# A change to a kernel

A Trainium2 kernel in raw Bass. Each change is traced through the code before it is run; then its result is given, and at the end why.

## The inputs

From the reference program:

~~~python
kernel_name = 'mk_perceiver_d2_seqx_r4_09e98b'
~~~

The reference program's inputs, by name, type and shape:

~~~text
x: float32 [8, 64, 256]
ctx_1024: float32 [8, 1024, 256]
fside_Bx16xSxS2_0: float32 [8, 16, 64, 1024]
L0_xattn_Wq: float32 [256, 256]
L0_xattn_Wk: float32 [256, 256]
L0_xattn_Wv: float32 [256, 256]
L0_xattn_Wo: float32 [256, 256]
L0_xattn_W1: float32 [1024, 256]
L0_xattn_b1: float32 [1024]
L0_xattn_W2: float32 [256, 1024]
L0_xattn_b2: float32 [256]
L0_xattn_g1: float32 [256]
L0_xattn_be1: float32 [256]
L0_xattn_g2: float32 [256]
L0_xattn_be2: float32 [256]
L0_attn_Ww: float32 [256, 256]
L0_attn_Wr: float32 [256, 256]
L0_attn_decay: float32 [4]
L0_attn_log_alpha: float32 [4]
L0_ffn_Wg: float32 [8, 256, 1024]
L0_ffn_Wu: float32 [8, 256, 1024]
L0_ffn_Wd: float32 [8, 1024, 256]
L1_xattn_Wq: float32 [256, 1024]
L1_xattn_Wkv: float32 [256, 2048]
L1_xattn_Wout: float32 [1024, 256]
L1_xattn_bout: float32 [256]
L1_attn_W_qkv: float32 [768, 256]
L1_attn_W_proj: float32 [256, 256]
L1_attn_b_proj: float32 [256]
L1_attn_ln_gamma: float32 [256]
L1_attn_ln_beta: float32 [256]
L1_attn_spatial_centers: float32 [256, 2]
L1_ffn_Wr: float32 [8, 256]
L1_ffn_br: float32 [8]
L1_ffn_W1: float32 [8, 1024, 256]
L1_ffn_b1: float32 [8, 1024]
L1_ffn_W2: float32 [8, 256, 1024]
L1_ffn_b2: float32 [8, 256]
~~~

## The kernel

This version passes the check below. Parts that the changes do not touch are left out, as marked.

~~~python
import numpy as np
import concourse.bass as bass
from concourse import mybir
from concourse.alu_op_type import AluOpType as ALU
F32 = mybir.dt.float32
F32R = mybir.dt.float32r
ACT = mybir.ActivationFunctionType
AX = mybir.AxisListType
P = 128
B, S, D = 8, 64, 256
TOK = B * S
NT = TOK // P
KC = D // P
KEYS = 1024
KT = KEYS // P
H, DK = 16, 16
FF, FC = 1024, 8
NEXP = 8
MH, MD = 4, 64
LEVELS = 6
XH, XD = 16, 64
GRP, GI = 8, 8
GM = KEYS // S
EPS = 1e-5
BIG = 1e30
def const_layout():
    p = np.arange(P)[:, None]
    c = np.arange(P)[None, :]
    c8 = np.arange(8)[None, :]
    i, j = c, p
    same = (i // S) == (j // S)
    parts = {
# ... lines 33 to 36 left out
        "half2": ((p % 32) // DK == np.arange(2)[None, :]),
        "group": np.where(p % GI == c % GI, 0.0, -BIG),
        "upper": same & (i > j),
        "dist": np.where(same & (i > j), i - j, 0),
        "low0": same & (p % 2 == 1) & (c == p - 1),
        "first": np.broadcast_to(8.0 - c8, (P, 8)),
        "rowsel": np.concatenate([np.broadcast_to(p == e, (P, P)) for e in range(NEXP)], 1),
    }
    for k in range(LEVELS):
        s = 2 ** k
        parts[f"up{k}"] = (i // (2 * s) == j // (2 * s)) & (i // s % 2 == 1) & (j // s % 2 == 0)
    at, where, cols = 0, {}, []
    for name, a in parts.items():
# ... lines 50 to 54 left out
CONST_AT, CONST = const_layout()
NVEC = 8
V_B2, V_G2, V_BE2, V_BOUT, V_BPROJ, V_LNG, V_LNB, V_RBR = range(NVEC)
TILES = [("V", n) for n in range(4)] + [("T", u, g) for u in range(6) for g in range(2)]
TILES += [("K", n) for n in range(4)] + [("T", u, g) for u in (6, 7) for g in range(2)]
def tile_bank(*tile):
    return 4 + TILES.index(tile) % 3
class Chain:
    def __init__(self, eng, sem):
        self.eng, self.sem, self.base, self.n = eng, sem, 0, 0
    def add(self, ins):
        self.n += 1
        return ins.then_inc(self.sem, 1)
    def sync(self):
        self.eng.wait_ge(self.sem, self.base + self.n)
    def step(self, ins):
        self.add(ins)
        self.sync()
    def enter(self, i, per):
        self.before, self.per = self.base + self.n, per
        self.base, self.n = i * per + self.before, 0
    def leave(self, times):
        assert self.n == self.per, self.n
        self.base, self.n = self.before + times * self.per, 0
def perceiver(nc, A, out):
    sems = {}
    def sem(name):
        if name not in sems:
            sems[name] = nc.alloc_semaphore(name)
        return sems[name]
    def sb(name, *shape):
        return nc.alloc_sbuf_tensor(name, [P, *shape], F32)
    consts = sb("consts", CONST.shape[1])
    x_tok = sb("x_tok", NT, D)
    xn_tok = sb("xn_tok", NT, D)
    y_tok = sb("y_tok", NT, D)
    tmp_tok = sb("tmp_tok", NT, D)
    xnT = sb("xnT", KC, TOK)
# ... lines 93 to 96 left out
    hT = sb("hT", FC, TOK)
    xnT_h = nc.alloc_sbuf_tensor("xnT_h", [P, KC, TOK], F32R)
    xnT_l = nc.alloc_sbuf_tensor("xnT_l", [P, KC, TOK], F32R)
    arena_base = nc.sbuf_base
    arena = sb("arena", 36000)
    PS = nc.alloc_psum_tensor("PS", [P, 8, 512], F32)
    def C(name):
        a, b = CONST_AT[name]
        return consts[:, a:b]
    class Carve:
        def __init__(self, at=0):
            self.at = at
        def __call__(self, *shape):
            n = int(np.prod(shape))
            v = arena[:, self.at:self.at + n]
            self.at += n
            assert self.at <= 36000, self.at
            if len(shape) == 1:
                return v
            names = "abcd"[:len(shape)]
            return v.rearrange(f"p ({' '.join(names)}) -> p {' '.join(names)}",
                               **{k: s for k, s in zip(names[1:], shape[1:])})
    def carve_r(carve, name, *shape):
        t = nc.alloc_sbuf_tensor_at(name, [P, *shape], F32R, offset=arena_base + 4 * carve.at)
        carve.at += int(np.prod(shape))
        assert carve.at <= 36000, carve.at
        return t
    def wide(ap):
        return ap.bitcast(F32)
    def bank(n, k=1):
        return PS[:, n:n + k, :].rearrange("p a b -> p (a b)")
    def bcast(ap, axis, shape):
        return ap.unsqueeze(axis).to_broadcast([ap.shape[0], *shape])
    def settle(eng, name):
        eng.sem_inc(sem(f"waited_{name}"), 1)
    stats = small[:, 0:24].rearrange("p (t s) -> p t s", t=NT)
    mv = small[:, 24:32].rearrange("p (t s) -> p t s", t=NT)
    var_eps, std, rstd = small[:, 32:36], small[:, 36:40], small[:, 40:44]
    zero8 = small[:, 64:64 + P]
# ... lines 136 to 142 left out
    ca.at = after_w
# ... lines 144 to 159 left out
    MT, IT, T, TT, CT, X = (cb(MH, NT, P) for _ in range(6))
# ... lines 161 to 164 left out
    CW = 6 * P
# ... lines 166 to 172 left out
    U = cd(KC, XH, TOK)
# ... lines 174 to 183 left out
    ve = ce(NT, D)
    Ze = ce(NT, H, S)
    Pz = ce(NT, H, P)
    PzT = ce(2, H, P)
    mxe, rse, rie = ce(NT, H), ce(NT, H), ce(NT, H)
    cf = Carve()
    wf1 = [cf(KC, FF) for _ in range(2)]
    wf2 = [cf(FC, D) for _ in range(2)]
    bf1 = [cf(FC) for _ in range(2)]
    wrt, b2f = cf(KC, NEXP), cf(D)
    rel = cf(2, TOK)
    logit, eq8, oh8 = cf(NT, NEXP), cf(NT, NEXP), cf(NT, NEXP)
    top = cf(NT)
    ohT = cf(TOK)
    chosen = cf(NEXP, TOK)
    def ln_dve(dve, ch, k, src, dst):
        for t in range(NT):
            ch.add(dve.bn_stats(stats[:, t, :], src[:, t, :]))
        ch.sync()
        for t in range(NT):
            ch.add(dve.bn_aggr(mv[:, t, :], stats[:, t, :]))
        ch.sync()
        dve.tensor_scalar_add(var_eps, mv[:, :, 1], EPS).then_inc(sem("ln_var"), 1)
        dve.wait_ge(sem("ln_std"), k)
        ch.step(dve.reciprocal(rstd, std))
        for t in range(NT):
            last = dve.tensor_scalar(dst[:, t, :], src[:, t, :], mv[:, t, 0:1], rstd[:, t:t + 1],
                                     ALU.subtract, ALU.mult)
            if t < NT - 1:
                ch.add(last)
        return last
    def ln_act(act, k):
        act.wait_ge(sem("ln_var"), k)
        act.activation(std, var_eps, ACT.Sqrt).then_inc(sem("ln_std"), 1)
    def tr_pe(pe, k, src, b0=0):
        pe.wait_ge(sem("tr_src"), k)
        for kc in range(KC):
            for t in range(NT):
                last = pe.transpose(PS[:, b0 + kc, t * P:(t + 1) * P],
                                    src[:, t, kc * P:(kc + 1) * P], C("ident"))
            last.then_inc(sem("tr_ps"), 1)
    def tr_dve(dve, k, dst, b0=0, affine=None):
        dve.wait_ge(sem("tr_ps"), 2 * k - 1)
        if affine:
            dve.tensor_scalar(dst[:, 0], bank(b0), cols[:, 0:1], cols[:, 2:3], ALU.mult,
                              ALU.add).then_inc(sem("tr_sb"), 1)
        else:
            dve.tensor_copy(dst[:, 0], bank(b0)).then_inc(sem("tr_sb"), 1)
    def tr_act(act, k, dst, b0=0, affine=None):
        act.wait_ge(sem("tr_ps"), 2 * k)
        if affine:
            act.activation(dst[:, 1], bank(b0 + 1), ACT.Identity, scale=cols[:, 1:2],
                           bias=cols[:, 3:4]).then_inc(sem("tr_sb"), 1)
        else:
            act.copy(dst[:, 1], bank(b0 + 1)).then_inc(sem("tr_sb"), 1)
    def split_act(act, k, b0=0):
        act.wait_ge(sem("tr_ps"), 2 * k)
        for kc in range(KC):
            act.copy(xnT_h[:, kc], bank(b0 + kc)).then_inc(sem("tr_h"), 1)
    def split_dve(dve, n, b0=0):
        for kc in range(KC):
            dve.wait_ge(sem("tr_h"), 2 * n + kc - 1)
            dve.tensor_tensor(xnT_l[:, kc], bank(b0 + kc), wide(xnT_h[:, kc]), ALU.subtract)\
               .then_inc(sem("tr_l"), 1)
    def mm3(pe, out, a, b, start=True, stop=True):
        pe.matmul(out, a[0], b[0], start=start, stop=False)
        pe.matmul(out, a[0], b[1], start=False, stop=False)
        return pe.matmul(out, a[1], b[0], start=False, stop=stop)
    def tok_mm(pe, lhsT, rhs, b0, s, n=D):
        kk = lhsT.shape[1]
        for t in range(NT):
            for k in range(kk):
                last = pe.matmul(PS[:, b0 + t // 2, (t % 2) * D:(t % 2) * D + n],
                                 lhsT[:, k, t * P:(t + 1) * P], rhs[:, k, 0:n],
                                 start=k == 0, stop=k == kk - 1)
            if t % 2:
                last.then_inc(s, 1)
    def two(ap, i):
        return ap[:, 2 * i:2 * i + 2, :].rearrange("p a b -> p (a b)")
    def vec(i):
        return bcast(vecs[:, i, :], 1, (2, D))
    def pair(ap, i):
        return ap[:, 2 * i:2 * i + 2, :]
    def bankpair(b):
        return PS[:, b, :].rearrange("p (a b) -> p a b", a=2)
    with nc.Block() as block:
        @block.sync
        def _(sp):
            sp.dma_start(x_tok[:], A["x"].rearrange("(t p) d -> p t d", p=P)).then_inc(sem("in_x"), 16)
            sp.dma_start(consts[:], A["consts"]).then_inc(sem("in_const"), 16)
            def w_in(dst, src, s):
                sp.dma_start(dst, src.rearrange("(k p) n -> p k n", p=P)).then_inc(sem(s), 16)
# ... lines 276 to 297 left out
            with sp.Fori(0, NEXP // 2) as i:
                for e2 in range(2):
                    sp.wait_ge(sem("c_wl"), i * 16 + 8 * e2 + 8)
                    settle(sp, "sp")
                    sp.dma_start(stage[e2], A["wall"][bass.ds(i * 2 + e2, 1)].rearrange("a p c n -> p (a c) n"))\
                      .then_inc(sem(f"c_w{e2}"), 16)
            sp.wait_ge(sem("x_tok"), 3)
            w_in(wq1, A["wq1"], "in_wq1")
            w_in(wkT1, A["wkT1"], "in_wk1")
            w_in(wv1, A["wv1"], "in_wvo1")
            w_in(wo1, A["wo1"], "in_wvo1")
            with sp.Fori(0, B) as b:
# ... lines 310 to 315 left out
                sp.dma_start(ctxG, A["ctxG"][bass.ds(b, 1)].rearrange("a p g n -> p (a g) n"))\
                  .then_inc(sem("d_ctxG"), 16)
            sp.wait_ge(sem("x_tok"), 4)
            w_in(wqkv, A["wqkv"], "in_wqkv")
            w_in(wproj, A["wproj"], "in_wproj")
            sp.wait_ge(sem("x_tok"), 5)
            w_in(wrt, A["wrt"], "in_wrt")
            sp.dma_start(b2f[0:NEXP], A["b2f"]).then_inc(sem("in_wrt"), 16)
            with sp.Fori(0, NEXP // 2) as i:
                for e2 in range(2):
                    sp.wait_ge(sem(f"f_wfree{e2}"), i + 1)
                    settle(sp, "sp")
                    e = bass.ds(i * 2 + e2, 1)
                    for dst, src in ((wf1, "w1f"), (wf2, "w2f")):
                        sp.dma_start(dst[e2], A[src][e].rearrange("a (k p) n -> p (a k) n", p=P))\
                          .then_inc(sem(f"f_w{e2}"), 16)
                    sp.dma_start(bf1[e2], A["b1f"][e].rearrange("a p n -> (a p) n"))\
                      .then_inc(sem(f"f_w{e2}"), 16)
            sp.wait_ge(sem("x_tok"), 6)
            sp.dma_start(out.rearrange("(t p) d -> p t d", p=P), x_tok[:]).then_inc(sem("stored"), 16)
            sp.wait_ge(sem("stored"), 16)
        @block.tensor
        def _(pe):
            pe.sem_inc(sem("a_tps"), 16)
            for e2 in range(2):
                pe.sem_inc(sem(f"f_wfree{e2}"), 1)
            pe.sem_inc(sem("d_sim"), 1)
            pe.sem_inc(sem("d_w"), 1)
            pe.sem_inc(sem("c_dn"), 4)
            pe.sem_inc(sem("f_dn"), 4)
            pe.wait_ge(sem("in_const"), 16)
            tr_pe(pe, 1, xn_tok)
            pe.wait_ge(sem("in_wq0"), 16)
            pe.wait_ge(sem("tr_sb"), 2)
            for mo in range(KC):
                for ki in range(KC):
                    last = pe.matmul(bank(2 + mo), wq0[:, ki, mo * P:(mo + 1) * P], xnT[:, ki],
                                     start=ki == 0, stop=ki == KC - 1)
                last.then_inc(sem("a_qps"), 1)
            def tile_free(b, *tile, keys=True):
                at = TILES.index(tile)
                back = 3
                while not keys and TILES[at - back][0] == "K":
                    back += 3
                old, ob = TILES[at - back], b if at >= back else b - 1
                if old[0] == "V":
                    pe.wait_ge(sem("a_vev"), ob * 4 + old[1] + 1)
                elif old[0] == "K":
                    pe.wait_ge(sem("a_kl"), (ob + 1) * 4 + old[1] + 1)
                else:
                    pe.wait_ge(sem(f"a_tev{old[2]}"), ob * 8 + old[1] + 3)
            def keys(b, free=lambda n: None):
                pe.wait_ge(sem("a_cl"), b * 2 + 3)
                for n in range(4):
                    free(n)
                    for ki in range(KC):
                        w, c = slice((n // 2) * P, (n // 2 + 1) * P), slice((n % 2) * 512, (n % 2 + 1) * 512)
                        last = mm3(pe, bank(tile_bank("K", n)), (wk_h[:, ki, w], wk_l[:, ki, w]),
                                   (ctx_h[:, ki, c], ctx_l[:, ki, c]), ki == 0, ki == KC - 1)
                    last.then_inc(sem("a_kps"), 1)
            def weighted(b, kc):
                for g in range(2):
                    pe.wait_ge(sem(f"a_tev{g}"), b * 8 + 4 * kc + 6)
                pe.wait_ge(sem("a_ot"), b * 2 + kc + 1)
                for kt in range(KT):
                    for j in range(4):
# ... lines 382 to 390 left out
                def scores(u):
                    if u % 4 == 0:
                        pe.wait_ge(sem("a_kl"), b * 4 + (2 if u < 4 else 4))
                        pe.wait_ge(sem("a_qz"), b * 4 + (2 if u < 4 else 4))
                    pe.wait_ge(sem("a_z"), b * 8 + u + 1)
                    kc, j = u // 4, u % 4
                    q = [t[:, kc, 2 * j:2 * j + 2, :].rearrange("p a b -> p (a b)") for t in (qz_h, qz_l)]
                    for half in range(2):
                        c = slice(half * 512, (half + 1) * 512)
                        last = mm3(pe, bank(2 * (u % 2) + half), q, (kT_h[:, kc, c], kT_l[:, kc, c]))
                    last.then_inc(sem("a_s"), 1)
                def transposes(u):
                    pe.wait_ge(sem("a_exp"), b * 8 + u + 1)
                    for g in range(2):
                        tile_free(b, "T", u, g, keys=not last_batch)
                        n = tile_bank("T", u, g)
                        for c in range(4):
                            last = pe.transpose(PS[:, n, c * P:(c + 1) * P],
                                                ring[:, u, (4 * g + c) * P:(4 * g + c + 1) * P], C("ident"))
                        last.then_inc(sem("a_tps"), 1)
# ... lines 411 to 435 left out
            def first_free(n):
                if n == 3:
                    pe.wait_ge(sem("a_kl"), 1)
# ... lines 439 to 517 left out
                def down(s):
                    pe.wait_ge(sem("c_hl"), i * 16 + s + 1)
                    for t in range(NT):
                        tk = slice(t * P, (t + 1) * P)
                        last = mm3(pe, PS[:, 4 + t, 0:D], (h_h[:, s % 4, tk], h_l[:, s % 4, tk]),
                                   (w_h[:, s % 4, 4 * P:], w_l[:, s % 4, 4 * P:]), False, False)
                    last.then_inc(sem("c_dn"), 1)
# ... lines 525 to 545 left out
            def q_mm(c):
                if c >= 2:
                    pe.wait_ge(sem("d_qa"), c - 1)
                    pe.wait_ge(sem("d_qd"), c - 1)
                for ki in range(KC):
                    last = pe.matmul(bank(c % 2), wq1[:, ki, c * P:(c + 1) * P], xnT[:, ki],
                                     start=ki == 0, stop=ki == KC - 1)
                last.then_inc(sem("d_q"), 1)
# ... lines 554 to 645 left out
            pe.wait_ge(sem("in_wrt"), 32)
            for t in range(NT):
                for ki in range(KC):
                    last = pe.matmul(PS[:, 2, t * NEXP:(t + 1) * NEXP], xnT[:, ki, t * P:(t + 1) * P],
                                     wrt[:, ki, :], start=ki == 0, stop=ki == KC - 1)
            last.then_inc(sem("f_log"), 1)
            pe.wait_ge(sem("f_oh"), 1)
            for t in range(NT):
                last = pe.transpose(PS[0:NEXP, 3, t * P:(t + 1) * P], oh8[:, t, :], C("ident"))
            last.then_inc(sem("f_oht"), 1)
            pe.wait_ge(sem("f_ohs"), 1)
            for e in range(NEXP):
                if e >= 2:
                    pe.wait_ge(sem("f_ch"), e - 1)
                a, _ = CONST_AT["rowsel"]
                pe.matmul(bank(e % 2), consts[0:NEXP, a + e * P:a + (e + 1) * P], ohT[0:NEXP],
                          start=True, stop=True).then_inc(sem("f_sel"), 1)
            pe.wait_ge(sem("f_ch"), NEXP)
            for t in range(NT):
                pe.matmul(PS[:, 4 + t, 0:D], ohT[0:NEXP, t * P:(t + 1) * P], b2f[0:NEXP],
                          start=True, stop=False)
            with pe.Fori(0, NEXP // 2) as i:
                def down(s):
                    pe.wait_ge(sem("f_hd"), i * 16 + s + 5)
                    for t in range(NT):
                        last = pe.matmul(PS[:, 4 + t, 0:D], hT[:, s % 4, t * P:(t + 1) * P],
                                         wf2[s // 8][:, s % 8, :], start=False, stop=False)
                    last.then_inc(sem("f_dn"), 1)
                    if s % 8 == 7:
                        pe.drain().then_inc(sem(f"f_wfree{s // 8}"), 1)
                for s in range(16):
                    e2, c = s // 8, s % 8
                    if c == 0:
                        pe.wait_ge(sem(f"f_w{e2}"), i * 48 + 48)
                    pe.wait_ge(sem("f_hd"), i * 16 + s + 1)
                    for ki in range(KC):
                        last = pe.matmul(bank(s % 4), wf1[e2][:, ki, c * P:(c + 1) * P], xnT[:, ki],
                                         start=ki == 0, stop=ki == KC - 1)
                    last.then_inc(sem("f_up"), 1)
                    if s >= 2:
                        down(s - 2)
                down(14)
                down(15)
            for t in range(NT):
                last = pe.matmul(PS[:, 4 + t, 0:D], zero8[0:NEXP], b2f[0:NEXP], start=False, stop=True)
            last.then_inc(sem("f_done"), 1)
        @block.scalar
        def _(act):
            act.sem_inc(sem("a_tev1"), 2)
            ln_act(act, 1)
            tr_act(act, 1, xnT)
# ... lines 697 to 699 left out
            for mo in range(KC):
                act.wait_ge(sem("a_qsb"), mo + 1)
                act.copy(q_h[:, mo], qT0[:, mo]).then_inc(sem("a_qh"), 1)
            act.wait_ge(sem("in_wkv0"), 32)
            act.copy(wk_h[:], wk0).then_inc(sem("a_wkvh"), 1)
            act.copy(wv_h[:], wv0).then_inc(sem("a_wkvh"), 1)
            def context(b, ki):
                act.wait_ge(sem("a_ctx_in"), b * 16 + 16)
                act.copy(ctx_h[:, ki], ctxT0[:, ki]).then_inc(sem("a_ch"), 1)
            def keys(b):
                for n in range(4):
                    act.wait_ge(sem("a_kps"), b * 4 + n + 1)
                    act.copy(kT_h[:, n // 2, (n % 2) * 512:(n % 2 + 1) * 512], bank(tile_bank("K", n)))\
                       .then_inc(sem("a_kh"), 1)
            def batch(b, last_batch=False):
                def exps(u):
                    act.wait_ge(sem("a_z"), b * 8 + u + 3)
                    act.activation(ring[:, u, :], ring[:, u, :], ACT.Exp, bias=nmax0[:, u:u + 1], scale=-1.0,
                                   accum_out=rsum0[:, u:u + 1]).then_inc(sem("a_exp"), 1)
                def evac(u):
                    act.wait_ge(sem("a_tps"), b * 16 + 2 * u + 18)
                    act.copy(pT[:, u % 4, 4:8, :].rearrange("p a b -> p (a b)"), bank(tile_bank("T", u, 1)))\
                       .then_inc(sem("a_tev1"), 1)
# ... lines 723 to 782 left out
            def weights(i, s):
                if s % 8 == 0:
                    act.wait_ge(sem(f"c_w{s // 8 % 2}"), (i + s // 16) * 16 + 16)
                act.wait_ge(sem("c_dn"), i * 16 + s + 1)
                act.copy(w_h[:, s % 4, :], stage[s // 8 % 2][:, s % 8, :]).then_inc(sem("c_wh"), 1)
            def experts(i, last_two=False):
                for s in range(16):
                    act.wait_ge(sem("c_g"), i * 16 + s + 1)
                    act.activation(sg[:, s % 2, :], bank(s % 2), ACT.Silu).then_inc(sem("c_sg"), 1)
                    if not (last_two and s >= 14):
                        weights(i, s + 2)
                    act.wait_ge(sem("c_hd"), i * 16 + s + 3)
                    act.wait_ge(sem("c_dn"), i * 16 + s + 1)
                    act.copy(h_h[:, s % 4, :], hm[:, s % 2, :]).then_inc(sem("c_hh"), 1)
# ... lines 797 to 804 left out
            for c in range(FC):
# ... lines 806 to 812 left out
                for h2 in range(2):
                    act.wait_ge(sem("d_u1"), 2 * c + h2 + 1)
                    act.copy(U[:, 1, 2 * c + h2, :], bank(3 + 2 * h2)).then_inc(sem("d_ue1"), 1)
            with act.Fori(0, B) as b:
                for hf in range(2):
                    act.wait_ge(sem("d_z"), b * 2 + hf + 1)
                    act.activation(Z[:, hf], Z[:, hf], ACT.Exp).then_inc(sem("d_e"), 1)
                for hf in range(2):
                    act.wait_ge(sem("d_t"), b * 2 + hf + 1)
                    act.copy(PTx[:, hf].rearrange("p a b -> p (a b)"), bank(2 + hf)).then_inc(sem("d_te"), 1)
                for hf in range(2):
                    act.wait_ge(sem("d_w"), b * 4 + hf * 2 + 3)
# ... lines 825 to 827 left out
            for c in range(FC):
                act.wait_ge(sem("d_o"), c + 1)
                act.copy(hT[:, c, :], bank(c % 2)).then_inc(sem("d_oe"), 1)
            ln_act(act, 7)
            tr_act(act, 8, xnT)
# ... lines 833 to 835 left out
            for i in range(2):
                act.wait_ge(sem("e_v"), i + 1)
                act.copy(two(ve, i), bank(6 + i)).then_inc(sem("e_qsb"), 1)
            for n in range(2 * NT):
                act.wait_ge(sem("e_z"), n + 1)
# ... lines 841 to 844 left out
                act.copy(PzT[:, n // 4 % 2, 4 * (n % 4):4 * (n % 4) + 4, :].rearrange("p a b -> p (a b)"),
                         bank(n % 4)).then_inc(sem("e_te"), 1)
            tr_act(act, 9, aT)
            ln_act(act, 8)
            ln_act(act, 9)
            tr_act(act, 10, xnT)
            act.wait_ge(sem("f_oht"), 1)
            act.copy(ohT[0:NEXP], PS[0:NEXP, 3, :]).then_inc(sem("f_ohs"), 1)
            for e in range(NEXP):
                act.wait_ge(sem("f_sel"), e + 1)
                act.copy(chosen[:, e, :], bank(e % 2)).then_inc(sem("f_ch"), 1)
            with act.Fori(0, NEXP // 2) as i:
                for s in range(16):
                    if s % 8 == 0:
                        act.wait_ge(sem(f"f_w{s // 8}"), i * 48 + 48)
                    act.wait_ge(sem("f_up"), i * 16 + s + 1)
                    act.wait_ge(sem("f_hd"), i * 16 + s + 3)
                    act.activation(rel[:, s % 2, :], bank(s % 4), ACT.Relu, bias=bf1[s // 8][:, s % 8:s % 8 + 1])\
                       .then_inc(sem("f_rel"), 1)
        @block.vector
        def _(dve):
            ch = Chain(dve, sem("dve_own"))
            dve.sem_inc(sem("a_z"), 2)
            dve.sem_inc(sem("a_tev0"), 2)
            dve.sem_inc(sem("a_ot"), 1)
            dve.sem_inc(sem("c_hd"), 2)
            dve.sem_inc(sem("a_cl"), 1)
            dve.sem_inc(sem("c_wl"), 16)
            dve.sem_inc(sem("f_hd"), 4)
            dve.memset(zero8, 0.0).then_inc(sem("c_zero"), 1)
            dve.wait_ge(sem("in_x"), 16)
            ln_dve(dve, ch, 1, x_tok, xn_tok).then_inc(sem("tr_src"), 1)
            tr_dve(dve, 1, xnT)
            def context(b, ki):
                dve.wait_ge(sem("a_ch"), b * 2 + ki + 1)
                dve.tensor_tensor(ctx_l[:, ki], ctxT0[:, ki], wide(ctx_h[:, ki]), ALU.subtract)\
                   .then_inc(sem("a_cl"), 1)
            def keys(b, also=lambda n: None):
                for n in range(4):
                    c = slice((n % 2) * 512, (n % 2 + 1) * 512)
                    dve.wait_ge(sem("a_kh"), b * 4 + n + 1)
                    dve.tensor_tensor(kT_l[:, n // 2, c], bank(tile_bank("K", n)), wide(kT_h[:, n // 2, c]),
                                      ALU.subtract).then_inc(sem("a_kl"), 1)
                    also(n)
            def queries(b, n):
                part, z = ((q_h, qz_h), (q_l, qz_l))[n % 2]
                dve.tensor_tensor(z[:, n // 2], bcast(wide(part[:, n // 2, bass.ds(b * S, S)]), 1, (8, S)),
                                  bcast(C("head8"), 2, (8, S)), ALU.mult).then_inc(sem("a_qz"), 1)
            def inverse(b, kc):
                dve.wait_ge(sem("a_exp"), b * 8 + 4 * kc + 4)
                ch.step(dve.reciprocal(rinv0, rsum0[:, 4 * kc:4 * kc + 4]))
                dve.tensor_tensor(rdiag, bcast(rinv0, 2, (4, 32)), bcast(C("pair32"), 1, (4, 32)),
                                  ALU.mult).then_inc(sem("a_rl"), 1)
            def outputs(b, kc):
                dve.wait_ge(sem("a_pv"), b * 2 + kc + 1)
                ch.step(dve.tensor_scalar(osel, PS[:, 7, 0:S], C("half2")[:, 0:1], None, ALU.mult))
                ch.step(dve.scalar_tensor_tensor(osel2, PS[:, 7, S:2 * S], C("half2")[:, 1:2], osel,
                                                 ALU.mult, ALU.add))
                dve.tensor_tensor(aT[:, kc, bass.ds(b * S, S)], osel2, PS[:, 7, P:P + S], ALU.mult)\
                   .then_inc(sem("a_ot"), 1)
            def batch(b, first=False, last_batch=False):
                def scores(u):
                    dve.wait_ge(sem("a_s"), b * 8 + u + 1)
                    dve.wait_ge(sem(f"a_bias_in{u}"), b * 16 + 16)
                    if not last_batch:
                        settle(dve, "dve")
                    dve.tensor_tensor_reduce(out=ring[:, u, :], in0=bank(2 * (u % 2), 2), in1=ring[:, u, :],
                                             scale=-1.0, scalar=3e38, op0=ALU.add, op1=ALU.min,
                                             accum_out=nmax0[:, u:u + 1]).then_inc(sem("a_z"), 1)
                def evac(u):
                    dve.wait_ge(sem("a_tps"), b * 16 + 2 * u + 17)
                    dve.tensor_copy(pT[:, u % 4, 0:4, :].rearrange("p a b -> p (a b)"), bank(tile_bank("T", u, 0)))\
                       .then_inc(sem("a_tev0"), 1)
# ... lines 918 to 975 left out
            dve.tensor_tensor(x_tok[:], x_tok[:], y_tok[:], ALU.add).then_inc(sem("x_tok"), 1)
            dve.wait_ge(sem("x_tok"), 1)
# ... lines 978 to 1010 left out
                ch.add(dve.tensor_tensor(T[:, h], tiles(C("ident")), T[:, h], ALU.subtract))
                ch.step(dve.tensor_tensor(TT[:, h], MT[:, h], tiles(C("up0")), ALU.mult))
                ch.step(dve.tensor_tensor(TT[:, h], tiles(C("ident")), TT[:, h], ALU.subtract))
# ... lines 1014 to 1041 left out
            dve.sem_inc(sem("x_tok"), 1)
            ln_dve(dve, ch, 5, x_tok, xn_tok).then_inc(sem("tr_src"), 1)
            def weights(i, s):
                dve.wait_ge(sem("c_wh"), i * 16 + s + 1)
                dve.tensor_tensor(w_l[:, s % 4, :], stage[s // 8 % 2][:, s % 8, :], wide(w_h[:, s % 4, :]),
                                  ALU.subtract).then_inc(sem("c_wl"), 1)
            def experts(i, last_two=False):
                for s in range(16):
                    dve.wait_ge(sem("c_sg"), i * 16 + s + 1)
                    dve.wait_ge(sem("c_u"), i * 16 + s + 1)
                    dve.tensor_tensor(hm[:, s % 2, :], bank(2 + s % 2), sg[:, s % 2, :], ALU.mult)\
                       .then_inc(sem("c_hd"), 1)
                    if not (last_two and s >= 14):
                        weights(i, s + 2)
                    dve.wait_ge(sem("c_hh"), i * 16 + s + 1)
                    dve.tensor_tensor(h_l[:, s % 4, :], hm[:, s % 2, :], wide(h_h[:, s % 4, :]), ALU.subtract)\
                       .then_inc(sem("c_hl"), 1)
# ... lines 1059 to 1068 left out
            dve.sem_inc(sem("x_tok"), 1)
# ... lines 1070 to 1118 left out
            dve.sem_inc(sem("x_tok"), 1)
# ... lines 1120 to 1159 left out
            dve.sem_inc(sem("x_tok"), 1)
            ln_dve(dve, ch, 9, x_tok, xn_tok).then_inc(sem("tr_src"), 1)
            tr_dve(dve, 10, xnT)
            dve.wait_ge(sem("f_log"), 1)
            router_b = bcast(vecs[:, V_RBR, 0:NEXP], 1, (NT, NEXP))
            ch.step(dve.tensor_tensor(logit, PS[:, 2, 0:NT * NEXP].rearrange("p (t e) -> p t e", t=NT), router_b,
                                      ALU.add))
            ch.step(dve.reduce_max(top, logit, axis=AX.X))
            ch.step(dve.tensor_tensor(eq8, logit, bcast(top, 2, (NT, NEXP)), ALU.is_equal))
            ch.step(dve.tensor_tensor(eq8, eq8, bcast(C("first"), 1, (NT, NEXP)), ALU.mult))
            ch.step(dve.reduce_max(top, eq8, axis=AX.X))
            dve.tensor_tensor(oh8, eq8, bcast(top, 2, (NT, NEXP)), ALU.is_equal).then_inc(sem("f_oh"), 1)
            dve.wait_ge(sem("f_ch"), NEXP)
            with dve.Fori(0, NEXP // 2) as i:
                for s in range(16):
                    dve.wait_ge(sem("f_rel"), i * 16 + s + 1)
                    dve.wait_ge(sem("f_dn"), i * 16 + s + 1)
                    dve.tensor_tensor(hT[:, s % 4, :], rel[:, s % 2, :],
                                      chosen[:, bass.ds(i * 2 + s // 8, 1), :].rearrange("p a n -> p (a n)"), ALU.mult)\
                       .then_inc(sem("f_hd"), 1)
            dve.wait_ge(sem("f_done"), 1)
            for t in range(NT):
                ch.add(dve.tensor_tensor(x_tok[:, t, :], PS[:, 4 + t, 0:D], x_tok[:, t, :], ALU.add))
            ch.sync()
            dve.sem_inc(sem("x_tok"), 1)
def kernel(**inputs):
    import concourse.bacc as bacc
    from concourse.bass_utils import run_bass_kernel_spmd as run
    a = {k: np.asarray(v) for k, v in inputs.items()}
    t = lambda k: np.ascontiguousarray(a[k].T)
    ctx = a["ctx_1024"]
    cols = np.concatenate([
        a["L0_xattn_g1"].reshape(KC, P).T, a["L0_xattn_be1"].reshape(KC, P).T,
        a["L0_xattn_b1"].reshape(FC, P).T,
        np.broadcast_to(a["L0_attn_decay"], (P, MH)), np.broadcast_to(a["L0_attn_log_alpha"], (P, MH))], 1)
    vecs = np.zeros((NVEC, D), np.float32)
    for i, k in enumerate(["L0_xattn_b2", "L0_xattn_g2", "L0_xattn_be2", "L1_xattn_bout", "L1_attn_b_proj",
                           "L1_attn_ln_gamma", "L1_attn_ln_beta"]):
        vecs[i] = a[k]
    vecs[V_RBR, :NEXP] = a["L1_ffn_br"]
    arrays = {
        "x": a["x"].reshape(TOK, D), "bias": a["fside_Bx16xSxS2_0"], "consts": CONST,
        "ctxT": ctx.transpose(0, 2, 1),
        "ctxG": ctx.reshape(B, GM, GRP, GI, D).transpose(0, 1, 3, 2, 4).reshape(B, P, GRP, D),
        "wq0": t("L0_xattn_Wq"), "wk0": t("L0_xattn_Wk"), "wv0": t("L0_xattn_Wv"), "wo0": t("L0_xattn_Wo"),
        "w1_0": t("L0_xattn_W1"), "w2_0": t("L0_xattn_W2"), "ww": t("L0_attn_Ww"), "wr": t("L0_attn_Wr"),
        "wall": np.concatenate(
            [a[k].reshape(NEXP, KC, P, FC, P).transpose(0, 2, 3, 1, 4).reshape(NEXP, P, FC, KC * P)
             for k in ("L0_ffn_Wg", "L0_ffn_Wu")]
            + [a["L0_ffn_Wd"].reshape(NEXP, FC, P, D).transpose(0, 2, 1, 3)], 3),
        "wq1": a["L1_xattn_Wq"], "wkT1": a["L1_xattn_Wkv"][:, :XH * XD].T, "wv1": a["L1_xattn_Wkv"][:, XH * XD:],
        "wo1": a["L1_xattn_Wout"], "wqkv": t("L1_attn_W_qkv"), "wproj": t("L1_attn_W_proj"),
        "wrt": t("L1_ffn_Wr"), "b2f": a["L1_ffn_b2"],
        "w1f": a["L1_ffn_W1"].transpose(0, 2, 1), "w2f": a["L1_ffn_W2"].transpose(0, 2, 1),
        "b1f": a["L1_ffn_b1"].reshape(NEXP, FC, P).transpose(0, 2, 1),
        "cols": cols, "vecs": vecs,
    }
    nc = bacc.Bacc("TRN2", target_bir_lowering=False, num_devices=1)
    A, sent = {}, {}
    for k, v in arrays.items():
        v = np.ascontiguousarray(v)
        sent[f"in_{k}"] = v
        A[k] = nc.dram_tensor(f"in_{k}", v.shape, mybir.dt.from_np(v.dtype), kind="ExternalInput").ap()
    out = nc.dram_tensor("out", (TOK, D), F32, kind="ExternalOutput").ap()
    perceiver(nc, A, out)
    r = run(nc, [sent], core_ids=[0])
    return r.results[0]["out"].reshape(B, S, D)
~~~

## The check

Each version is built for the chip and then run in the instruction-level simulator with its race detector on. The run must end, and the outputs must be finite and agree with the reference within bounds. A version can fail by a data race, a semaphore race, a deadlock, NaN or inf, wrong values, a read of memory that it has not written, or a refusal by the build. The simulator fills memory that was never written with NaN and refuses most reads of bytes that still belong to an earlier tile.

## Change 1, to the kernel above

~~~diff
--- before.py
+++ after.py
@@ -16,6 +16,8 @@
 H, DK = 16, 16
 FF, FC = 1024, 8
 NEXP = 8
+NB = NT + NEXP - 1
+ROW1 = KC * FF + FC * D + FC
 MH, MD = 4, 64
 LEVELS = 6
 XH, XD = 16, 64
@@ -40,7 +42,15 @@
         "dist": np.where(same & (i > j), i - j, 0),
         "low0": same & (p % 2 == 1) & (c == p - 1),
         "first": np.broadcast_to(8.0 - c8, (P, 8)),
-        "rowsel": np.concatenate([np.broadcast_to(p == e, (P, P)) for e in range(NEXP)], 1),
+        "ones": np.ones((P, P)),
+        "earlier": (p < c),
+        "column": np.broadcast_to(c, (P, P)),
+        "row": p,
+        "full": np.broadcast_to(P * np.arange(NT), (P, NT)),
+        "before": np.broadcast_to((P * (c8.T > c8)).reshape(1, -1), (P, NEXP * NEXP)),
+        "upto": np.broadcast_to((P * (c8.T >= c8)).reshape(1, -1), (P, NEXP * NEXP)),
+        "block": np.broadcast_to(P * np.arange(NB), (P, NB)),
+        "slot": p + P * np.arange(NB),
     }
     for k in range(LEVELS):
         s = 2 ** k
@@ -187,15 +197,29 @@
     PzT = ce(2, H, P)
     mxe, rse, rie = ce(NT, H), ce(NT, H), ce(NT, H)
     cf = Carve()
-    wf1 = [cf(KC, FF) for _ in range(2)]
-    wf2 = [cf(FC, D) for _ in range(2)]
-    bf1 = [cf(FC) for _ in range(2)]
+    wblk = cf(3, ROW1)
+    wf1 = [wblk[:, j, 0:KC * FF].rearrange("p (k n) -> p k n", k=KC) for j in range(3)]
+    wf2 = [wblk[:, j, KC * FF:KC * FF + FC * D].rearrange("p (k n) -> p k n", k=FC) for j in range(3)]
+    bf1 = [wblk[:, j, KC * FF + FC * D:] for j in range(3)]
     wrt, b2f = cf(KC, NEXP), cf(D)
-    rel = cf(2, TOK)
     logit, eq8, oh8 = cf(NT, NEXP), cf(NT, NEXP), cf(NT, NEXP)
     top = cf(NT)
-    ohT = cf(TOK)
-    chosen = cf(NEXP, TOK)
+    ohT8 = cf(TOK)
+    over, blocks8 = cf(NEXP, NT), cf(NEXP)
+    ends3, ends, starts3, starts = cf(NEXP, NEXP), cf(NEXP), cf(NEXP, NEXP), cf(NEXP)
+    ended, owner, owner_row = cf(NB, NEXP), cf(NB), cf(NB)
+    place3, place = cf(NT, NEXP), cf(NT)
+    rel_place = cf(NB, NT)
+    placed = cf(NT, P)
+    placeT = cf(TOK)
+    xg = cf(KC, P)
+    hb = cf(FC, P)
+    xn_h, xn_l = carve_r(cf, "xn_h", NT, D), carve_r(cf, "xn_l", NT, D)
+    pick = carve_r(cf, "pick", 3, NT, P)
+    pickT = carve_r(cf, "pickT", 3, TOK)
+    yb_h, yb_l = carve_r(cf, "yb_h", D), carve_r(cf, "yb_l", D)
+    rows = nc.alloc_sbuf_tensor_at("rows", [P, NB], mybir.dt.int32, offset=arena_base + 4 * cf.at)
+    cf(NB)
     def ln_dve(dve, ch, k, src, dst):
         for t in range(NT):
             ch.add(dve.bn_stats(stats[:, t, :], src[:, t, :]))
@@ -321,28 +345,24 @@
             sp.wait_ge(sem("x_tok"), 5)
             w_in(wrt, A["wrt"], "in_wrt")
             sp.dma_start(b2f[0:NEXP], A["b2f"]).then_inc(sem("in_wrt"), 16)
-            with sp.Fori(0, NEXP // 2) as i:
-                for e2 in range(2):
-                    sp.wait_ge(sem(f"f_wfree{e2}"), i + 1)
-                    settle(sp, "sp")
-                    e = bass.ds(i * 2 + e2, 1)
-                    for dst, src in ((wf1, "w1f"), (wf2, "w2f")):
-                        sp.dma_start(dst[e2], A[src][e].rearrange("a (k p) n -> p (a k) n", p=P))\
-                          .then_inc(sem(f"f_w{e2}"), 16)
-                    sp.dma_start(bf1[e2], A["b1f"][e].rearrange("a p n -> (a p) n"))\
-                      .then_inc(sem(f"f_w{e2}"), 16)
             sp.wait_ge(sem("x_tok"), 6)
             sp.dma_start(out.rearrange("(t p) d -> p t d", p=P), x_tok[:]).then_inc(sem("stored"), 16)
             sp.wait_ge(sem("stored"), 16)
+        @block.gpsimd
+        def _(pool):
+            pool.wait_ge(sem("f_rows"), 1)
+            for k in range(NB):
+                if k >= 3:
+                    pool.wait_ge(sem("f_dn"), k - 2)
+                pool.indirect_dma_start(wblk[:, k % 3, :], None, A["wf"],
+                                        bass.IndirectOffsetOnAxis(ap=rows[:, k:k + 1], axis=0))\
+                    .then_inc(sem(f"f_w{k % 3}"), 16)
         @block.tensor
         def _(pe):
             pe.sem_inc(sem("a_tps"), 16)
-            for e2 in range(2):
-                pe.sem_inc(sem(f"f_wfree{e2}"), 1)
             pe.sem_inc(sem("d_sim"), 1)
             pe.sem_inc(sem("d_w"), 1)
             pe.sem_inc(sem("c_dn"), 4)
-            pe.sem_inc(sem("f_dn"), 4)
             pe.wait_ge(sem("in_const"), 16)
             tr_pe(pe, 1, xn_tok)
             pe.wait_ge(sem("in_wq0"), 16)
@@ -649,45 +669,71 @@
                     last = pe.matmul(PS[:, 2, t * NEXP:(t + 1) * NEXP], xnT[:, ki, t * P:(t + 1) * P],
                                      wrt[:, ki, :], start=ki == 0, stop=ki == KC - 1)
             last.then_inc(sem("f_log"), 1)
-            pe.wait_ge(sem("f_oh"), 1)
+            pe.wait_ge(sem("f_oh8"), 1)
+            for t in range(NT + 1):
+                for t2 in range(min(t + 1, NT)):
+                    last = pe.matmul(PS[:, 4, t * NEXP:(t + 1) * NEXP], C("earlier" if t2 == t else "ones"),
+                                     oh8[:, t2, :], start=t2 == 0, stop=t2 == min(t, NT - 1))
+            last.then_inc(sem("f_count"), 1)
             for t in range(NT):
                 last = pe.transpose(PS[0:NEXP, 3, t * P:(t + 1) * P], oh8[:, t, :], C("ident"))
             last.then_inc(sem("f_oht"), 1)
+            def gather(k, j):
+                pe.wait_ge(sem("f_pick"), k + 1)
+                for kc in range(KC):
+                    for t in range(NT):
+                        for part in (xn_h, xn_l):
+                            last = pe.matmul(PS[:, 0, kc * P:(kc + 1) * P], part[:, t, kc * P:(kc + 1) * P],
+                                             pick[:, j, t, :], start=t == 0 and part is xn_h,
+                                             stop=t == NT - 1 and part is xn_l)
+                last.then_inc(sem("f_x"), 1)
+            def scatter(k, j):
+                pe.wait_ge(sem("f_yl"), k + 1)
+                pe.wait_ge(sem("f_pickT"), k + 1)
+                for t in range(NT):
+                    for part in (yb_h, yb_l):
+                        pe.matmul(PS[:, 6 + t // 2, (t % 2) * D:(t % 2 + 1) * D],
+                                  pickT[:, j, t * P:(t + 1) * P], part[:], start=False, stop=False)
+            def step(i, j, first=False, last_step=False):
+                k = i * 3 + j
+                pe.wait_ge(sem(f"f_w{j}"), i * 16 + 16)
+                pe.wait_ge(sem("f_xg"), k + 1)
+                for c in (0, 4, 1, 5, 2, 6, 3, 7):
+                    for ki in range(KC):
+                        last = pe.matmul(PS[:, 1 + c // 4, (c % 4) * P:(c % 4 + 1) * P],
+                                         wf1[j][:, ki, c * P:(c + 1) * P], xg[:, ki, :],
+                                         start=ki == 0, stop=ki == KC - 1)
+                    last.then_inc(sem("f_upd" if c // 4 else "f_upa"), 1)
+                if not first:
+                    scatter(k - 1, (j + 2) % 3)
+                if not last_step:
+                    gather(k + 1, (j + 1) % 3)
+                for n, c in enumerate((0, 4, 1, 5, 2, 6, 3, 7)):
+                    pe.wait_ge(sem("f_hd" if c // 4 else "f_ha"), k * 4 + c % 4 + 1)
+                    last = pe.matmul(PS[:, 5, 0:D], hb[:, c, :], wf2[j][:, c, :], start=n == 0, stop=n == FC - 1)
+                last.then_inc(sem("f_dn"), 1)
+            pe.wait_ge(sem("f_xnl"), 1)
+            gather(0, 0)
+            pe.wait_ge(sem("f_placed"), 1)
+            pe.matmul(bank(4), C("ones"), placed.rearrange("p a b -> p (a b)"), start=True, stop=True)\
+              .then_inc(sem("f_place"), 1)
             pe.wait_ge(sem("f_ohs"), 1)
-            for e in range(NEXP):
-                if e >= 2:
-                    pe.wait_ge(sem("f_ch"), e - 1)
-                a, _ = CONST_AT["rowsel"]
-                pe.matmul(bank(e % 2), consts[0:NEXP, a + e * P:a + (e + 1) * P], ohT[0:NEXP],
-                          start=True, stop=True).then_inc(sem("f_sel"), 1)
-            pe.wait_ge(sem("f_ch"), NEXP)
             for t in range(NT):
-                pe.matmul(PS[:, 4 + t, 0:D], ohT[0:NEXP, t * P:(t + 1) * P], b2f[0:NEXP],
-                          start=True, stop=False)
-            with pe.Fori(0, NEXP // 2) as i:
-                def down(s):
-                    pe.wait_ge(sem("f_hd"), i * 16 + s + 5)
-                    for t in range(NT):
-                        last = pe.matmul(PS[:, 4 + t, 0:D], hT[:, s % 4, t * P:(t + 1) * P],
-                                         wf2[s // 8][:, s % 8, :], start=False, stop=False)
-                    last.then_inc(sem("f_dn"), 1)
-                    if s % 8 == 7:
-                        pe.drain().then_inc(sem(f"f_wfree{s // 8}"), 1)
-                for s in range(16):
-                    e2, c = s // 8, s % 8
-                    if c == 0:
-                        pe.wait_ge(sem(f"f_w{e2}"), i * 48 + 48)
-                    pe.wait_ge(sem("f_hd"), i * 16 + s + 1)
-                    for ki in range(KC):
-                        last = pe.matmul(bank(s % 4), wf1[e2][:, ki, c * P:(c + 1) * P], xnT[:, ki],
-                                         start=ki == 0, stop=ki == KC - 1)
-                    last.then_inc(sem("f_up"), 1)
-                    if s >= 2:
-                        down(s - 2)
-                down(14)
-                down(15)
-            for t in range(NT):
-                last = pe.matmul(PS[:, 4 + t, 0:D], zero8[0:NEXP], b2f[0:NEXP], start=False, stop=True)
+                if t % 2 == 0:
+                    pe.matmul(bank(6 + t // 2), zero8, two(xn_tok, 0), start=True, stop=False)
+                pe.matmul(PS[:, 6 + t // 2, (t % 2) * D:(t % 2 + 1) * D], ohT8[0:NEXP, t * P:(t + 1) * P],
+                          b2f[0:NEXP], start=False, stop=False)
+            step(0, 0, first=True)
+            step(0, 1)
+            step(0, 2)
+            with pe.Fori(1, NB // 3) as i:
+                for j in range(3):
+                    step(i, j)
+            step(NB // 3, 0)
+            step(NB // 3, 1, last_step=True)
+            scatter(NB - 1, 1)
+            for i in range(2):
+                last = pe.matmul(bank(6 + i), zero8, two(xn_tok, 0), start=False, stop=True)
             last.then_inc(sem("f_done"), 1)
         @block.scalar
         def _(act):
@@ -848,19 +894,39 @@
             ln_act(act, 8)
             ln_act(act, 9)
             tr_act(act, 10, xnT)
+            act.copy(xn_h[:].rearrange("p a b -> p (a b)"), xn_tok[:].rearrange("p a b -> p (a b)"))\
+               .then_inc(sem("f_xnh"), 1)
             act.wait_ge(sem("f_oht"), 1)
-            act.copy(ohT[0:NEXP], PS[0:NEXP, 3, :]).then_inc(sem("f_ohs"), 1)
-            for e in range(NEXP):
-                act.wait_ge(sem("f_sel"), e + 1)
-                act.copy(chosen[:, e, :], bank(e % 2)).then_inc(sem("f_ch"), 1)
-            with act.Fori(0, NEXP // 2) as i:
-                for s in range(16):
-                    if s % 8 == 0:
-                        act.wait_ge(sem(f"f_w{s // 8}"), i * 48 + 48)
-                    act.wait_ge(sem("f_up"), i * 16 + s + 1)
-                    act.wait_ge(sem("f_hd"), i * 16 + s + 3)
-                    act.activation(rel[:, s % 2, :], bank(s % 4), ACT.Relu, bias=bf1[s // 8][:, s % 8:s % 8 + 1])\
-                       .then_inc(sem("f_rel"), 1)
+            act.copy(ohT8[0:NEXP], PS[0:NEXP, 3, :]).then_inc(sem("f_ohs"), 1)
+            def tokens(k):
+                act.wait_ge(sem("f_x"), k + 1)
+                act.copy(xg.rearrange("p a b -> p (a b)"), PS[:, 0, 0:KC * P]).then_inc(sem("f_xg"), 1)
+            def result(k):
+                act.wait_ge(sem("f_dn"), k + 1)
+                act.copy(yb_h[:], PS[:, 5, 0:D]).then_inc(sem("f_yh"), 1)
+            def step(i, j, first=False, last_step=False):
+                k = i * 3 + j
+                if not first:
+                    result(k - 1)
+                act.wait_ge(sem(f"f_w{j}"), i * 16 + 16)
+                for c in range(4):
+                    act.wait_ge(sem("f_upa"), k * 4 + c + 1)
+                    act.activation(hb[:, c, :], PS[:, 1, c * P:(c + 1) * P], ACT.Relu, bias=bf1[j][:, c:c + 1])\
+                       .then_inc(sem("f_ha"), 1)
+                if not last_step:
+                    tokens(k + 1)
+            tokens(0)
+            act.wait_ge(sem("f_place"), 1)
+            act.copy(placeT, bank(4)).then_inc(sem("f_placeT"), 1)
+            step(0, 0, first=True)
+            step(0, 1)
+            step(0, 2)
+            with act.Fori(1, NB // 3) as i:
+                for j in range(3):
+                    step(i, j)
+            step(NB // 3, 0)
+            step(NB // 3, 1, last_step=True)
+            result(NB - 1)
         @block.vector
         def _(dve):
             ch = Chain(dve, sem("dve_own"))
@@ -870,7 +936,6 @@
             dve.sem_inc(sem("c_hd"), 2)
             dve.sem_inc(sem("a_cl"), 1)
             dve.sem_inc(sem("c_wl"), 16)
-            dve.sem_inc(sem("f_hd"), 4)
             dve.memset(zero8, 0.0).then_inc(sem("c_zero"), 1)
             dve.wait_ge(sem("in_x"), 16)
             ln_dve(dve, ch, 1, x_tok, xn_tok).then_inc(sem("tr_src"), 1)
@@ -1168,18 +1233,68 @@
             ch.step(dve.tensor_tensor(eq8, logit, bcast(top, 2, (NT, NEXP)), ALU.is_equal))
             ch.step(dve.tensor_tensor(eq8, eq8, bcast(C("first"), 1, (NT, NEXP)), ALU.mult))
             ch.step(dve.reduce_max(top, eq8, axis=AX.X))
-            dve.tensor_tensor(oh8, eq8, bcast(top, 2, (NT, NEXP)), ALU.is_equal).then_inc(sem("f_oh"), 1)
-            dve.wait_ge(sem("f_ch"), NEXP)
-            with dve.Fori(0, NEXP // 2) as i:
-                for s in range(16):
-                    dve.wait_ge(sem("f_rel"), i * 16 + s + 1)
-                    dve.wait_ge(sem("f_dn"), i * 16 + s + 1)
-                    dve.tensor_tensor(hT[:, s % 4, :], rel[:, s % 2, :],
-                                      chosen[:, bass.ds(i * 2 + s // 8, 1), :].rearrange("p a n -> p (a n)"), ALU.mult)\
-                       .then_inc(sem("f_hd"), 1)
+            dve.tensor_tensor(oh8, eq8, bcast(top, 2, (NT, NEXP)), ALU.is_equal).then_inc(sem("f_oh8"), 1)
+            dve.wait_ge(sem("f_xnh"), 1)
+            dve.tensor_tensor(xn_l[:], xn_tok[:], wide(xn_h[:]), ALU.subtract).then_inc(sem("f_xnl"), 1)
+            dve.wait_ge(sem("f_count"), 1)
+            ch.step(dve.tensor_tensor(over, bcast(PS[:, 4, NT * NEXP:(NT + 1) * NEXP], 2, (NEXP, NT)),
+                                      bcast(C("full"), 1, (NEXP, NT)), ALU.is_gt))
+            ch.step(dve.reduce_sum(blocks8, over, axis=AX.X))
+            square = lambda ap: ap.rearrange("p (a b) -> p a b", a=NEXP)
+            ch.add(dve.tensor_tensor(ends3, bcast(blocks8, 1, (NEXP, NEXP)), square(C("upto")), ALU.mult))
+            ch.step(dve.tensor_tensor(starts3, bcast(blocks8, 1, (NEXP, NEXP)), square(C("before")), ALU.mult))
+            ch.add(dve.reduce_sum(ends, ends3, axis=AX.X))
+            ch.step(dve.reduce_sum(starts, starts3, axis=AX.X))
+            ch.add(dve.tensor_tensor(ended, bcast(ends, 1, (NB, NEXP)), bcast(C("block"), 2, (NB, NEXP)), ALU.is_le))
+            ch.step(dve.tensor_tensor(place3, PS[:, 4, 0:NT * NEXP].rearrange("p (t e) -> p t e", t=NT),
+                                      bcast(starts, 1, (NT, NEXP)), ALU.add))
+            ch.add(dve.reduce_sum(owner, ended, axis=AX.X))
+            ch.step(dve.tensor_tensor(place3, place3, oh8, ALU.mult))
+            ch.step(dve.tensor_scalar(owner, owner, float(NEXP - 1), float(P), ALU.min, ALU.mult))
+            ch.step(dve.tensor_scalar(owner_row, owner, C("row")[:, 0:1], None, ALU.add))
+            dve.tensor_copy(rows[:], owner_row).then_inc(sem("f_rows"), 1)
+            ch.step(dve.reduce_sum(place, place3, axis=AX.X))
+            ch.step(dve.tensor_tensor(rel_place, bcast(place, 1, (NB, NT)), bcast(C("block"), 2, (NB, NT)),
+                                      ALU.subtract))
+            def picks(k, j):
+                dve.tensor_tensor(pick[:, j], bcast(C("column"), 1, (NT, P)),
+                                  bcast(rel_place[:, bass.ds(k, 1), :].rearrange("p a t -> p (a t)"), 2, (NT, P)),
+                                  ALU.is_equal).then_inc(sem("f_pick"), 1)
+            def picksT(k, j):
+                dve.tensor_tensor(pickT[:, j, :], placeT, C("slot")[:, bass.ds(k, 1)].to_broadcast([P, TOK]),
+                                  ALU.is_equal).then_inc(sem("f_pickT"), 1)
+            def result(k):
+                dve.wait_ge(sem("f_yh"), k + 1)
+                dve.tensor_tensor(yb_l[:], PS[:, 5, 0:D], wide(yb_h[:]), ALU.subtract).then_inc(sem("f_yl"), 1)
+            def step(i, j, first=False, last_steps=False):
+                k = i * 3 + j
+                if not first:
+                    result(k - 1)
+                dve.wait_ge(sem(f"f_w{j}"), i * 16 + 16)
+                for c in range(4):
+                    dve.wait_ge(sem("f_upd"), k * 4 + c + 1)
+                    dve.tensor_scalar(hb[:, 4 + c, :], PS[:, 2, c * P:(c + 1) * P], bf1[j][:, 4 + c:5 + c], 0.0,
+                                      ALU.add, ALU.max).then_inc(sem("f_hd"), 1)
+                if not last_steps:
+                    picks(k + 2, (j + 2) % 3)
+                picksT(k, j)
+            picks(0, 0)
+            dve.tensor_tensor(placed, bcast(C("ident"), 1, (NT, P)), bcast(place, 2, (NT, P)), ALU.mult)\
+               .then_inc(sem("f_placed"), 1)
+            picks(1, 1)
+            dve.wait_ge(sem("f_placeT"), 1)
+            step(0, 0, first=True)
+            step(0, 1)
+            step(0, 2)
+            with dve.Fori(1, NB // 3) as i:
+                for j in range(3):
+                    step(i, j)
+            step(NB // 3, 0, last_steps=True)
+            step(NB // 3, 1, last_steps=True)
+            result(NB - 1)
             dve.wait_ge(sem("f_done"), 1)
-            for t in range(NT):
-                ch.add(dve.tensor_tensor(x_tok[:, t, :], PS[:, 4 + t, 0:D], x_tok[:, t, :], ALU.add))
+            for i in range(2):
+                ch.add(dve.tensor_tensor(two(x_tok, i), bank(6 + i), two(x_tok, i), ALU.add))
             ch.sync()
             dve.sem_inc(sem("x_tok"), 1)
 def kernel(**inputs):
@@ -1210,8 +1325,10 @@
         "wq1": a["L1_xattn_Wq"], "wkT1": a["L1_xattn_Wkv"][:, :XH * XD].T, "wv1": a["L1_xattn_Wkv"][:, XH * XD:],
         "wo1": a["L1_xattn_Wout"], "wqkv": t("L1_attn_W_qkv"), "wproj": t("L1_attn_W_proj"),
         "wrt": t("L1_ffn_Wr"), "b2f": a["L1_ffn_b2"],
-        "w1f": a["L1_ffn_W1"].transpose(0, 2, 1), "w2f": a["L1_ffn_W2"].transpose(0, 2, 1),
-        "b1f": a["L1_ffn_b1"].reshape(NEXP, FC, P).transpose(0, 2, 1),
+        "wf": np.concatenate(
+            [a["L1_ffn_W1"].reshape(NEXP, FF, KC, P).transpose(0, 3, 2, 1).reshape(NEXP * P, KC * FF),
+             a["L1_ffn_W2"].reshape(NEXP, D, FC, P).transpose(0, 3, 2, 1).reshape(NEXP * P, FC * D),
+             a["L1_ffn_b1"].reshape(NEXP, FC, P).transpose(0, 2, 1).reshape(NEXP * P, FC)], 1),
         "cols": cols, "vecs": vecs,
     }
     nc = bacc.Bacc("TRN2", target_bir_lowering=False, num_devices=1)
~~~

### Trace

1. Hunks in order.
- Constants: `NB = 4+8-1 = 11`, `ROW1 = 2048+2048+8 = 4104`.
- `const_layout`: `rowsel` (1024 columns) goes. `ones`, `earlier`, `column`, `row`, `full`, `before`, `upto`, `block`, `slot` come (539 columns).
- Carve `cf`: `wblk` with three slots, routing scratch, F32R pairs, int32 `rows`.
- SP: the expert weight loop goes, and with it the `f_wfree` waits.
- New gpsimd block: 11 indirect loads into `wblk[:, k % 3]`, counted by `f_w0..2`.
- PE: seeds of `f_wfree` and `f_dn` go. Counting uses bank 4, one-hot transposes bank 3, gather bank 0, up 1 and 2, down 5, output 6 and 7.
- ACT and DVE: matching steps. The `f_hd` seed goes.
- Host: one `wf` array of [1024, 4104].

2. Space. `wblk` is 12312 floats. The rest is near 9,100: `hb` 1024, `xn_h/xn_l` 2048, `pick` and `pickT` 3072, `placed` and `placeT` 1024, `ohT8` 512, `yb` 512, `xg` 256, and small pieces. The total is near 21,400 of 36000, and `consts` shrinks. Parts of `const_layout` are left out, but the new shapes, such as [128,1] and [128,11], are plain columns like `half2`.

3. Counting. For t=0..3, matmuls use `ones` for t2<t and `earlier` for t2==t; t=4 uses `ones` for all four. `stop` falls at t2=0,1,2,3,3. Each group finishes before the next `start=True` in bank 4, and the Trainium skill (PSUM page) says that flag clears bits, not data, so earlier columns survive. `earlier[p,c] = p<c` as stationary gives the number of preceding tokens.

4. Placement. `over` compares totals with 0,128,256,384, so its sum is ceil(total/128). The sum over experts is at most 4+7=11=`NB`. `upto[a,b]=128*(a>=b)` gives ends, and `before` gives starts. `owner` counts ends <= 128k and is capped at 7, so unused blocks still index rows below 1024. `owner*128+p` matches the `wf` row order (expert, p). `add`/`step` pairs sync before every dependent read: `owner` is reduced under `ch.add`, and the following `place3` `ch.step` waits for both.

5. Host layout. W1 becomes (e,p,k,ff), W2 (e,p,c,d), b1 (e,p,c); `wf1`, `wf2` and `bf1` cut at 2048 and 4096. These match the old `(k p) n -> p k n` view.

6. Does the gather pick the right tokens? `pick[token,t,slot]` is `column == place-128k`. The matmul of `xn_h/xn_l` with it gives [feature, slot], and the F32R operands pair with F32R. Empty slots give zero. `placeT` is `ones` times `ident*place`, so every partition holds each token's place; `pickT` compares with `p+128k`. Relu of the bias in an empty slot is never scattered. b2 enters once through `ohT8`. Values agree.

7. Weight slots. DMA k=3 waits `f_dn >= 1`. PE increments that after waiting on all `f_ha` and `f_hd` of block 0, so ACT and DVE have read `bf1[0]` and have passed `f_w0 >= 16`. Middle: k=7, slot 1, waits 5, meaning block 4 is done. Last: k=10, slot 1, waits 8, block 7 done. Waits `i*16+16` are 16, 32, 48, 64 for i=0..3, with one DMA in flight per semaphore. No intermediate count can satisfy them. The first loads wait on `f_rows`, which follows `x_tok` 5 on DVE and, through `f_log`, PE; ACT is covered through `f_xnh`.

8. Loop trips. Steps 0,1,2, then i=1,2 (k=3..8), then 9 and 10 make 11. Picks: 0 and 1 before, k+2 from steps 0..8, total 11. In step 1, picks(3) overwrites slot 0; DVE has waited `f_yh >= 1`, hence `f_dn >= 1`, and gather(0) is earlier on PE. `pickT` slot j was last read by scatter(k-3), in PE step k-2, before the `f_dn` already seen.

9. Could the steps deadlock? Step k on PE needs `f_xg >= k+1`. ACT makes the next one after gather(k+1), which follows the up matmuls. Scatter(k-1) needs `f_yl >= k`, from DVE `result(k-1)`, from ACT `result(k-1)`, from `f_dn >= k`, issued by the previous step. `f_pickT >= k` comes at the end of DVE step k-1. Startup: gather(0) needs `f_xnl` and `f_pick`; what they need from PE, such as `f_log` and `f_count`, is already issued. The last scatter waits `f_yl >= 11`, supplied by `result(NB - 1)`. Everything is supplied.

10. Reuse of buffers. `xg` is rewritten after `f_x >= k+2`, whose matmul follows the up matmuls that read `xg`; the skill's TensorE page says MATMULs complete in program order. `hb` is rewritten after `f_dn`. `yb_h` for block k is rewritten after `f_dn >= k+1`, and scatter(k-1) precedes that. DVE reads bank 5 in `result(k)` before `f_yl`, which PE waits on before the next down. Bank 4 is overwritten by `placed` only after `f_placed`, behind both DVE reads.

11. Output banks. `zero8` times finite `xn_tok` opens banks 6 and 7 over 512 columns with `start=True`. Bias and scatters use `start=False` over half-banks, and a final zero matmul stops the full bank. No other `start=True` touches them. The sum stays intact.

12. Bank sharing inside a step. PE writes chunks in order 0,4,1,5,...; chunk 0 fires `f_upa`, after which ACT reads `PS[:, 1, 0:128]`. PE goes on to chunk 4 in bank 2, then chunk 1 in bank 1 at columns 128:256. Does anything order ACT's read before that write? No wait on `f_ha` stands there; the first is before the down matmuls. The same holds for DVE in bank 2. The bytes are disjoint, so no datum is torn by overlap, and ACT and DVE use separate banks. Yet the PSUM page describes a same-bank, same-quadrant collision even for disjoint columns. The alternation leaves one two-matmul fp32 chunk in the other bank between, which makes simultaneous access less likely but does not exclude it. This remains a real exposure; whether the check raises it by order, by timing or not at all is not shown by the code.

13. Weighing. Routing, slots, counts, layouts and space all close. The riskiest new access for memory is the indirect reload of `wblk`, closed by `pool.wait_ge(sem("f_dn"), k - 2)`. The single open matter is the unordered bank 1 and bank 2 sharing; if it is caught, it appears first in step 0 as a bank conflict. The forecast leans to a pass, with that as the alternative.

Verdict before the run: it passes the check (chance of passing: 62 in 100).

### Result

The version was refused by the build.

~~~text
AssertionError: SBUF tensor xn_h_65 offset=146728 not aligned to 32
  line 1341, in kernel: perceiver(nc, A, out)
  line 217, in perceiver: xn_h, xn_l = carve_r(cf, "xn_h", NT, D), carve_r(cf, "xn_l", NT, D)
  line 130, in carve_r: t = nc.alloc_sbuf_tensor_at(name, [P, *shape], F32R, offset=arena_base + 4 * carve.at)
~~~

## Trying a fix

The build refuses `xn_h` because its byte offset 146728 is not a multiple of 32; it leaves a remainder of 8. `carve_r` computes that offset as `arena_base + 4 * carve.at`. Recounting `cf`, `wblk` takes 12312 floats and the pieces through `hb` bring `cf.at` to 15874, or 63496 bytes. The implied `arena_base` is 83232, which is aligned, while 15874 is two floats past a multiple of 8. The change set this off by placing F32R tensors after odd-sized scratch pieces such as `owner` and `top`. Step 2 checked only the total space. The repair can advance the cursor to a multiple of 8 floats before allocation and keep the gap counted. Doing that in `carve_r` covers all six F32R tensors. Their sizes are multiples of 8, so `rows`, which uses `cf.at` directly, then starts at 21512 and is aligned too.

~~~diff
--- before.py
+++ after.py
@@ -128,4 +128,5 @@
                                **{k: s for k, s in zip(names[1:], shape[1:])})
     def carve_r(carve, name, *shape):
+        carve.at = (carve.at + 7) // 8 * 8
         t = nc.alloc_sbuf_tensor_at(name, [P, *shape], F32R, offset=arena_base + 4 * carve.at)
         carve.at += int(np.prod(shape))
~~~

The cursor moves from 15874 to 15880, so `xn_h` starts at 146752, a multiple of 32. The later F32R tensors and `rows` stay aligned, and the carve ends at 21523, below 36000. Earlier uses of `carve_r` already passed and should not move. The remaining risk is a fault hidden by the build refusal, chiefly the unordered sharing of banks 1 and 2, or the indirect load. A pass is still more likely. Chance of passing: 76 in 100.

The patched version failed with a data race.

~~~text
PsumBankConflict: PSUM bank conflict (core 0): Activation READ(PS) and the earlier PE WRITE(PS) both use PSUM bank 1, partitions 0-31, and nothing orders them: the earlier instruction is PE instruction #4695 and engine Activation is only synchronized with PE instructions through #4687. Two engines may not access one 2048-byte PSUM bank within the same 32-partition quadrant at the same time, reads included and whether or not their bytes overlap (here partitions 0-127 on PE and 0-127 on Activation): the bank is one single-ported RAM per partition and the hardware does not arbitrate. On trn2 the NEFF runs to completion and NRT reports TRAINIUM_NC_ERROR_TYPE_PSUM_COLLISION (NRT_EXEC_COMPLETED_WITH_ERR, code 1004), a colliding read can return corrupted data and a colliding Activation or DVE write is mostly dropped; measured for every pairing of a PE write, an Activation read or write and a DVE read or write in one block, clean across quadrants and across banks. Order the two with a semaphore wait, or put them on different banks. (neuron-cc's scheduler fences such pairs, in a pass concours
~~~

### A second try, on top of the first

The first try's cause was right and its fault is gone: the build completes, and a hidden fault now shows. Step 12 of the trace had found it and left it open. The message puts PE's write #4695 and Activation's read in PSUM bank 1, partitions 0-31, while Activation is synchronized with PE only through #4687; its last line is cut. In `step`, chunk 0 fires `f_upa`, ACT's Relu reads `PS[:, 1, 0:128]`, and PE goes on through chunk 4 to chunk 1 in bank 1, with no `f_ha` wait before the down matmuls. DVE has the same slip in bank 2. Before each chunk after a bank's first, PE can wait for the previous chunk's read. Banks 3 and 4 would only postpone the reuse, so the wait belongs in the chunk loop.

~~~diff
--- before.py
+++ after.py
@@ -701,4 +701,6 @@
                 pe.wait_ge(sem("f_xg"), k + 1)
                 for c in (0, 4, 1, 5, 2, 6, 3, 7):
+                    if c % 4:
+                        pe.wait_ge(sem("f_hd" if c // 4 else "f_ha"), k * 4 + c % 4)
                     for ki in range(KC):
                         last = pe.matmul(PS[:, 1 + c // 4, (c % 4) * P:(c % 4 + 1) * P],
~~~

Before chunk 1, PE waits `f_ha >= k * 4 + 1`, which follows ACT's read of chunk 0; chunk 5 does the same with `f_hd` for bank 2. A step's first chunks already follow the previous down waits. Each awaited read needs only issued chunks and the previous block's `f_dn` and `f_yh`, so no cycle appears. Banks 0 and 5 are ordered by `f_xg` and `f_yl`. The main remaining risk is a further hidden fault, such as in the indirect load or the values. Chance of passing: 80 in 100.

The patched version passed the check.

The pass confirms both repairs together: the rounded carve and the waits in the chunk loop; it was not run on a chip. The patch cures the faults, giving up PE's overlap with the previous chunk's read in the same bank. "Needs only issued chunks" is too narrow: ACT also waits on `f_w`, `f_x` and, at the start, `f_place`, and DVE on `f_w` and, at the start, `f_placeT`. PE has issued the matmuls behind `f_x` and `f_place` before the waits in question, so still no cycle appears. The earlier uses of `carve_r` stand in left-out lines. Since the build got past them before it refused `xn_h`, their starts are multiples of 32 bytes, and the rounding leaves them where they are.

## Why change 1 failed

The builder requires a tensor placed by `alloc_sbuf_tensor_at` to start at a multiple of 32 bytes. That rule comes from its message; it is separate from the element-size alignment of operands that the Trainium skill's SBUF page describes. The old `cf` section called no `carve_r`.

For the second fault, the skill's PSUM page forbids two engines to access one bank and quadrant at once, even at disjoint columns. The old up matmuls cycled whole banks with `bank(s % 4)`, and PE waited on `f_hd` before reuse.

On a chip. The build refuses this version, so no program exists and nothing reaches a chip.

The trace in hindsight. Step 2 went wrong. It summed `cf` as "near 21,400 of 36000", compared that only with the limit and called the space sound; the exact unpadded sum is 21517. It did not ask where `carve_r(cf, "xn_h", NT, D)` starts, though the pieces before it include sizes that are not multiples of 8 floats. Step 13 repeated the error with "layouts and space all close".

Step 12 was right that ACT's read of bank 1 and PE's next write there are unordered, and DVE's read in bank 2 likewise. It left open whether the check works by order, and the forecast leaned to a pass. Once the build completed, the check refused the missing order in bank 1.

To carry over. When a change places tensors with `alloc_sbuf_tensor_at` behind a running carve, add up the exact start of each and test it against the builder's 32-byte alignment, not just the total against the space limit. When PE fills a PSUM bank in pieces that another engine reads one by one, look for semaphore waits that order each read before PE's next write to that bank in the same 32-partition quadrant; disjoint columns are not enough.
